# A change to a kernel

A Trainium2 kernel in raw Bass. Each change is traced through the code before it is run; then its result is given, and at the end why.

## The inputs

The reference program's inputs, by name, type and shape:

~~~text
L0_attn_a_x: float32 [8, 1024, 128]
L0_attn_a_Wqkv: float32 [384, 128]
L0_attn_a_bqkv: float32 [384]
L0_attn_a_gq: float32 [128]
L0_attn_a_gk: float32 [128]
L0_attn_a_Wout: float32 [128, 128]
L0_attn_a_bout: float32 [128]
L0_attn_a_gout: float32 [128]
L0_attn_b_time_decay: float32 [128]
L0_attn_b_time_first: float32 [128]
L0_attn_b_time_mix_k: float32 [1, 1, 128]
L0_attn_b_time_mix_v: float32 [1, 1, 128]
L0_attn_b_time_mix_r: float32 [1, 1, 128]
L0_attn_b_Wk: float32 [128, 128]
L0_attn_b_Wv: float32 [128, 128]
L0_attn_b_Wr: float32 [128, 128]
L0_attn_b_Wo: float32 [128, 128]
L0_ffn_Wr: float32 [8, 128]
L0_ffn_br: float32 [8]
L0_ffn_Wl1: float32 [8, 128, 512]
L0_ffn_bl1: float32 [8, 512]
L0_ffn_Wl2: float32 [8, 256, 128]
L0_ffn_bl2: float32 [8, 128]
L0_ffn_biases_N: float32 [8]
~~~

## The kernel

This version passes the check below. Parts that the changes do not touch are left out, as marked.

~~~python
from contextlib import ExitStack
import concourse.bass as bass
from concourse import mybir
F32 = mybir.dt.float32
F32R = mybir.dt.float32r
BF16 = mybir.dt.bfloat16
I32 = mybir.dt.int32
U32 = mybir.dt.uint32
ALU = mybir.AluOpType
ACT = mybir.ActivationFunctionType
AX = mybir.AxisListType
P = 128
BATCH, SEQ, D = 8, 1024, 128
TOKENS = BATCH * SEQ
TPC = 4
CHUNK = TPC * P
HALVES = SEQ // CHUNK
CHUNKS = TOKENS // CHUNK
TILES = TOKENS // P
HEADS, DH = 16, 8
NE, TOPK, HID = 8, 2, 256
HCH = HID // P
ROW_W = D + 2
NO_RESULT = TOKENS * TOPK
REGION = TOKENS + P
STEP = 8
XTILES = -(-(TOKENS * TOPK // P + NE - 1) // STEP) * STEP
LOADED = XTILES + STEP
RES_W = D + HEADS
BT = HALVES * TPC
RING = 4
LN_EPS, RMS_EPS, LIN_EPS = 1e-5, 1.1920929e-07, 1e-6
NO_PAST = -1e38
B_QKV, B_OUT = 0, 3 * D
# ... lines 35 to 41 left out
K_TILE = K_PART + 1
# ... lines 43 to 45 left out
def program(nc, x, cosine, sine, consts, w_qkv, w_out, g_qk, g_qk_swapped, g_out, bias_cols, w_router,
            router_rows, w_up, w_down, channel, w_k, w_v, w_r, w_o, out):
    with ExitStack() as ctx:
        def sb(name, shape, dt=F32):
            return ctx.enter_context(nc.sbuf_tensor(name, shape, dt))
        def sem(name):
            return ctx.enter_context(nc.semaphore(name))
        def sem2(name):
            return [sem(f"{name}{c}") for c in range(HALVES)]
# ... lines 55 to 57 left out
        x3_dram = dram("x3_dram", [TOKENS, D])
# ... lines 59 to 71 left out
        rope_c = sb("rope_c", [P, SEQ // P, 2 * D])
        rope_s = sb("rope_s", [P, SEQ // P, 2 * D])
# ... lines 74 to 92 left out
        halves = lambda name, shape, dt=F32: [sb(f"{name}{c}", shape, dt) for c in range(HALVES)]
        xin = halves("xin", [P, TPC, D])
        xold = halves("xold", [P, TPC, D])
        xsum = xold
        xmid = halves("xmid", [P, TPC, D])
        xres = halves("xres", [P, TPC, D])
        hmix = halves("hmix", [P, TPC, D])
        hffn = halves("hffn", [P, TPC, ROW_W])
        stats = halves("stats", [P, TPC, 6])
# ... lines 102 to 107 stand in the diff
        rstd2 = halves("rstd2_", [P, TPC])
        hffn_t = halves("hffn_t", [P, CHUNK])
        qkv = halves("qkv", [P, TPC, 3 * D + 1])
        rotated = halves("rotated", [P, TPC, 2 * D])
        rope2 = sb("rope2", [P, TPC, 2 * D])
        num = sb("num", [P, 1 + SEQ])
# ... lines 114 to 119 stand in the diff
        qk_rstd = halves("qk_rstd", [P, 2, TPC])
        state = sb("state", [P, RES_W])
        den_a = halves("den_a", [P, TPC, HEADS])
        rden = halves("rden", [P, TPC, HEADS])
        out_sum = halves("out_sum", [P, TPC])
        out_dev = halves("out_dev", [P, TPC])
        out_rstd = halves("out_rstd", [P, TPC])
# ... lines 127 to 130 left out
        top_f = sb("top_f", [P, BT, TOPK])
        onehot = sb("onehot", [P, BT, TOPK, NE])
# ... lines 133 to 144 left out
        past, past_j = (flat(rotated[i])[:, 0:(NE - 1) * LOADED].rearrange("p (e t) -> p e t", e=NE - 1) for i in range(2))
        cos_sb, sin_sb = (flat(rotated[i]).rearrange("p (t d) -> p t d", d=D) for i in range(2))
        top_all = sb("top_all", [P, TILES])
        gate_w = sb("gate_w", [P, TILES, TOPK])
        gate_sum = sb("gate_sum", [P, TILES])
        gate_all = sb("gate_all", [P, TILES, TOPK])
        count = sb("count", [P, NE])
# ... lines 152 to 154 left out
        cum = sb("cum", [P, NE])
        cum_rows = sb("cum_rows", [P, NE])
        jump = sb("jump", [P, NE])
        tail_f = sb("tail_f", [P, NE])
# ... lines 159 to 165 stand in the diff
        xtile = [sb(f"xtile{i}", [P, ROW_W]) for i in range(STEP)]
        result_row = [sb(f"result_row{i}", [P, 1], I32) for i in range(STEP)]
        ytile = [sb(f"ytile{i}", [P, D]) for i in range(STEP)]
# ... lines 169 to 175 stand in the diff
        y_b, e_r = (rope_s[:, i * TPC:(i + 1) * TPC, :].rearrange("p j n -> p (j n)") for i in range(2))
        gap, ev = (a[:].rearrange("p j n -> p (j n)") for a in rotated)
        gap_past = rope2[:].rearrange("p j n -> p (j n)")
        rwkv = squares[:].rearrange("p a j n -> p (a j n)")
# ... lines 180 to 186 stand in the diff
        with nc.sbuf_tensor("expo", [P, 4, SEQ], F32) as expo:
# ... lines 188 to 193 stand in the diff
        tiles4 = lambda a: a.rearrange("p (j n) -> p j n", j=TPC)
        ps_half = [bank[0], bank[1]]
        ps_small = bank[2]
        ps_vk = bank[3]
# ... lines 198 to 208 left out
        consts_in, weights_in, rope_in, experts_in = sem("consts_in"), sem("weights_in"), sem("rope_in"), sem("experts_in")
        bias_in, split_out, rows_in, rows_zero = sem("bias_in"), sem("split_out"), sem("rows_in"), sem("rows_zero")
        dve_step, act_step = sem("dve_step"), sem("act_step")
        setup_done, split_done = sem("setup_done"), sem("split_done")
        x_loaded, xold_loaded, x_stored = sem2("x_loaded"), sem2("xold_loaded"), sem2("x_stored")
        var_ready, dev_ready, h_ready, h_turned, ht_ready = (
            sem2("var_ready"), sem2("dev_ready"), sem2("h_ready"), sem2("h_turned"), sem2("ht_ready"))
        qkv_done, qkv_taken, qkdev_ready, qkrstd_ready, rotated_ready = (
            sem("qkv_done"), sem("qkv_taken"), sem2("qkdev_ready"), sem2("qkrstd_ready"), sem2("rotated_ready"))
        kf_ready, qf_ready, qf_turned, qft_ready = sem2("kf_ready"), sem2("qf_ready"), sem2("qf_turned"), sem2("qft_ready")
# ... lines 219 to 224 stand in the diff
        place_ready = sem("place_ready")
        queued = sem2("queued")
        seen_ready, count_ready, tail_ready, tails_queued = (
            sem("seen_ready"), sem("count_ready"), sem("tail_ready"), sem("tails_queued"))
        table_ready, gate_in, gate_exp = sem("table_ready"), sem("gate_in"), sem("gate_exp")
        xtile_in = [sem(f"xtile_in{i}") for i in range(STEP)]
        hi_ready, lo_ready = sem("hi_ready"), sem("lo_ready")
        xhi_ready, xlo_ready = sem("xhi_ready"), sem("xlo_ready")
        xtile_turned, up_ready, silu_ready, gated_ready = (
            sem("xtile_turned"), sem("up_ready"), sem("silu_ready"), sem("gated_ready"))
        gated_turned, gatedt_ready, y_ready, ytile_ready = (
            sem("gated_turned"), sem("gatedt_ready"), sem("y_ready"), sem("ytile_ready"))
        y_stored = [sem(f"y_stored{i}") for i in range(STEP)]
        results_in, place_taken = sem2("results_in"), sem("place_taken")
        gates_ready, gate_taken, weighted, first_added, xsum_ready = (
            sem("gates_ready"), sem("gate_taken"), sem2("weighted"), sem2("first_added"), sem2("xsum_ready"))
        k_ready, v_ready, r_ready = sem("k_ready"), sem("v_ready"), sem("r_ready")
        past_expo, past_ex, now_expo, gap_ready, now_ex, er_ready = (
            sem("past_expo"), sem("past_ex"), sem("now_expo"), sem("gap_ready"), sem("now_ex"), sem("er_ready"))
# ... lines 244 to 249 stand in the diff
            return dram_ap[bass.ds(chunk * CHUNK, CHUNK), :].rearrange("(j p) d -> p j d", p=P)
        FIRST, SECOND = 0, 1
        N_TURN, N_UP, N_GATE, N_GTURN, N_BACK = (XTILES + ahead for ahead in (5, 3, 2, 1, 0))
        SCATTERS = 16 * TPC * TOPK
# ... lines 254 to 277 left out
        def _(sp):
            sp.dma_start(bias_sb[:], bias_cols).then_inc(bias_in, 16)
            for c in range(HALVES):
                sp.dma_start(xin[c][:], rows(x, c)).then_inc(x_loaded[c], 16)
            for group, loaded in ((FIRST_USED, consts_in), (ROPE, rope_in), (WEIGHTS, weights_in)):
                for dst, src in group:
                    sp.dma_start(dst, src).then_inc(loaded, 16)
            for c in range(HALVES):
                sp.dma_start(xold[c][:], rows(x, c)).then_inc(xold_loaded[c], 16)
            for dst, src in EXPERTS:
                sp.dma_start(dst, src).then_inc(experts_in, 16)
            def load_results(chunk, dst, loaded):
                rows_of = result_dram[bass.ds(chunk * (CHUNK * TOPK), CHUNK * TOPK), :]
                sp.dma_start(dst.rearrange("p (j k) d -> p j k d", k=TOPK),
                             rows_of.rearrange("(j p k) d -> p j k d", p=P, k=TOPK)).then_inc(loaded, 16)
            def store(c, m, dst, row):
                sp.wait_ge(xres_ready[c], m)
                sp.dma_start(rows(dst, row * HALVES + c), xres[c][:]).then_inc(x_stored[c], 16)
            def tails(f):
                sp.wait_ge(tail_ready, f + 1)
                for e in range(NE):
                    row = sp.value_load(tail_i[0:1, e:e + 1], min_val=0, max_val=NE * REGION - P)
                    sp.dma_start(queue_dram[bass.ds(row, P), :], tail_rows[:]).then_inc(tails_queued, 16)
            def experts(f):
                tails(f)
                for c in range(HALVES):
                    sp.wait_ge(queued[c], 16 + SCATTERS * BATCH * (f + 1))
                sp.wait_ge(tails_queued, 16 * NE * (f + 1))
                sp.wait_ge(table_ready, f + 1)
                def load(t, i):
                    row = sp.value_load(tile_row[0:1, bass.ds(t, 1)], min_val=0, max_val=NE * REGION - P)
                    sp.dma_start(xtile[i][:], queue_dram[bass.ds(row, P), :]).then_inc(xtile_in[i], 16)
                for t in range(STEP):
                    load(t, t)
                with sp.Fori(0, XTILES // STEP) as n:
                    for i in range(STEP):
                        sp.wait_ge(gated_ready, n * STEP + (i + 1 + f * N_GATE))
                        load(n * STEP + (i + STEP), i)
                for i in range(STEP):
                    sp.wait_ge(xtile_in[i], 16 * (LOADED // STEP) * (f + 1))
                    sp.wait_ge(y_stored[i], 16 * (N_BACK // STEP * (f + 1) + 1))
# ... lines 319 to 321 left out
            def next_residual(m):
                for c in range(HALVES):
                    store(c, m, x1_dram, m - 1)
                    sp.dma_start(xold[c][:], rows(x, m * HALVES + c)).then_inc(xold_loaded[c], 16)
            for c in range(HALVES):
                sp.wait_ge(h_ready[c], 1)
                sp.dma_start(xin[c][:], rows(x, HALVES + c)).then_inc(x_loaded[c], 16)
            with sp.Fori(1, BATCH - 1) as m:
                for c in range(HALVES):
                    sp.wait_ge(h_ready[c], m + 1)
                    sp.dma_start(xin[c][:], rows(x, m * HALVES + (HALVES + c))).then_inc(x_loaded[c], 16)
                next_residual(m)
            next_residual(BATCH - 1)
            for c in range(HALVES):
                store(c, BATCH, x1_dram, BATCH - 1)
                sp.wait_ge(x_stored[c], 16 * (BATCH + 1))
                sp.dma_start(xin[c][:], rows(x1_dram, c)).then_inc(x_loaded[c], 16)
            experts(FIRST)
            def load_sums(m):
                for c in range(HALVES):
                    sp.wait_ge(xsum_ready[c], m)
                    sp.dma_start(xin[c][:], rows(x1_dram, m * HALVES + c)).then_inc(x_loaded[c], 16)
                    load_results(m * HALVES + c, back_x[c], results_in[c])
            load_sums(1)
            with sp.Fori(BATCH + 1, 2 * BATCH - 1) as m:
                load_sums(m - (BATCH - 1))
                for c in range(HALVES):
                    store(c, m, x3_dram, m - (1 + BATCH))
            for c in range(HALVES):
                store(c, 2 * BATCH - 1, x3_dram, BATCH - 2)
            for c in range(HALVES):
# ... lines 353 to 361 stand in the diff
            for i in range(RING):
                load_final(i, i)
            with sp.Fori(1, CHUNKS // RING) as n:
                for i in range(RING):
                    sp.wait_ge(final_ready, n * RING + (i + 1 - RING))
                    load_final(i, n * RING + i)
                    store_final(i, n * RING + (i - RING))
            for i in range(RING):
                sp.wait_ge(final_ready, CHUNKS - RING + i + 1)
                store_final(i, CHUNKS - RING + i)
            for i in range(RING):
                sp.wait_ge(out_stored[i], 16 * (CHUNKS // RING + 1))
        @block.gpsimd
        def _(pool):
            def scatter(m):
                pool.wait_ge(place_ready, m)
                pool.sem_inc(place_taken, 1)
                for c in range(HALVES):
                    for j in range(TPC):
                        for k in range(TOPK):
                            at = (c * TPC + j) * TOPK + k
                            nc.gpsimd.indirect_dma_start(
                                queue_dram, bass.IndirectOffsetOnAxis(ap=place_i[:, at:at + 1], axis=0),
                                hffn[c][:, j, :], None).then_inc(queued[c], 16)
# ... lines 386 to 400 left out
            for c in range(HALVES):
                pool.dma_start(queue_dram[bass.ds((c + 1) * REGION - 1, 1), :], tail_rows[0:1, :]).then_inc(queued[c], 16)
# ... lines 403 to 409 left out
            def combine(c, m):
# ... lines 411 to 413 left out
                nc.gpsimd.tensor_tensor(xsum[c][:], xin[c][:], y[:, :, 0, :], ALU.add).then_inc(first_added[c], 1)
                pool.wait_ge(first_added[c], m)
                nc.gpsimd.tensor_tensor(xsum[c][:], xsum[c][:], y[:, :, 1, :], ALU.add).then_inc(xsum_ready[c], 1)
            def next_sums(m):
                for c in range(HALVES):
                    pool.wait_ge(xold_copied[c], m)
                    pool.wait_ge(h_ready[c], m + BATCH)
# ... lines 421 to 432 left out
        def _(act):
# ... lines 434 to 437 left out
            def settle(ins):
                step[0] += 1
                ins.then_inc(act_step, 1)
                act.wait_ge(act_step, step[0])
# ... lines 442 to 447 stand in the diff
            def empty_qkv(m, tiles):
                for tile in tiles:
                    c, j = divmod(tile, TPC)
                    act.wait_ge(qkv_done, m * BT + (tile + 1 - BT))
                    nc.scalar.activation(qkv[c][:, j, 0:3 * D], ps_qkv[j % 2][:, 0:3 * D], ACT.Copy).then_inc(qkv_taken, 1)
            def norms(c, m):
                act.wait_ge(qkv_taken, m * BT + ((c + 1) * TPC - BT))
                for half in range(2):
                    for j in range(TPC):
                        last = nc.scalar.activation(squares[:, half, j, :], qkv[c][:, j, half * D:(half + 1) * D], ACT.Square,
                                                    accum_out=sumsq[c][:, half, j:j + 1])
                settle(last)
                nc.scalar.activation(qk_dev[c][:], sumsq[c][:], ACT.Sqrt, bias=rms_eps[:, 0:1], scale=1.0 / D).then_inc(qkdev_ready[c], 1)
            def out_norms(c, m):
                act.wait_ge(out_ready[c], m)
                for j in range(TPC):
                    last = nc.scalar.activation(out_squares[:, j, :], tiles4(ps_half[c])[:, j, :], ACT.Square,
                                                accum_out=out_sum[c][:, j:j + 1])
                settle(last)
                nc.scalar.activation(out_dev[c][:], out_sum[c][:], ACT.Sqrt, bias=rms_eps[:, 0:1], scale=1.0 / D).then_inc(outdev_ready[c], 1)
            def scale_relu(c, m):
                act.wait_ge(rotated_ready[c], m)
                act.wait_ge(qkrstd_ready[c], m)
                for half, dst, ready in ((1, kf[c], kf_ready[c]), (0, qf[c], qf_ready[c])):
                    for j in range(TPC):
                        last = nc.scalar.activation(dst[:, j, :], rotated[c][:, j, half * D:(half + 1) * D], ACT.Relu,
                                                    scale=qk_rstd[c][:, half, j:j + 1])
                    last.then_inc(ready, 1)
            def attention(done, turned, ahead):
# ... lines 477 to 482 left out
                        copy_turned(c, done, attn_turned, ps_half[c], attn_t[c][:], attnt_ready)
                if turned is not None:
                    copy_turned(0, turned, qf_turned, ps_turn[0], qf_t[0][:], qft_ready)
                    scale_relu(1, turned)
# ... lines 487 to 492 stand in the diff
                if turned is not None:
                    copy_turned(1, turned, qf_turned, ps_turn[1], qf_t[1][:], qft_ready)
                if ahead is not None:
                    for c in both:
                        copy_turned(c, ahead, h_turned, ps_turn[c], hmix_t[c][:], ht_ready)
                    empty_qkv(ahead, range(0, BT - 2))
                if done is not None:
                    for c in both:
                        deviations(c, done, var2_ready, moment2, dev2, dev2_ready)
                if ahead is not None:
                    empty_qkv(ahead, range(BT - 2, BT))
# ... lines 504 to 530 left out
            def weigh(y, g, done):
                for at in range(TPC * TOPK):
                    last = nc.scalar.activation(y[:, at, :], y[:, at, :], ACT.Copy, scale=g[:, at:at + 1])
                last.then_inc(done, 1)
            def weight(m):
                nc.scalar.activation(gate[:].rearrange("p (j k) -> p j k", k=TOPK),
                                     gate_all[:, bass.ds(m * BT - BT, BT), :], ACT.Copy).then_inc(gate_taken, 1)
                act.wait_ge(gate_taken, m)
                for c in range(HALVES):
                    act.wait_ge(results_in[c], m * 16)
                    weigh(back_x[c], gate[:, c * TPC * TOPK:(c + 1) * TPC * TOPK], weighted[c])
                act.wait_ge(weighted[HALVES - 1], m)
            def weight_final(n):
                nc.scalar.activation(gate4[:].rearrange("p (j k) -> p j k", k=TOPK),
# ... lines 545 to 556 stand in the diff
            def keep_sums(m):
                for c in range(HALVES):
                    act.wait_ge(xsum_ready[c], m)
                    nc.scalar.activation(xmid[c][:], xsum[c][:], ACT.Copy).then_inc(xold_copied[c], 1)
            def exponentials(m):
# ... lines 562 to 565 left out
                nc.scalar.activation(expo[:, 1, :], gap, ACT.Relu, scale=-1.0).then_inc(gap_ready, 1)
                act.wait_ge(gap_ready, m)
                nc.scalar.activation(expo[:, 0:2, :], expo[:, 0:2, :], ACT.Exp, scale=-1.0).then_inc(now_ex, 1)
                act.wait_ge(r_ready, m)
                nc.scalar.activation(e_r, ps_r, ACT.Exp, scale=-1.0).then_inc(er_ready, 1)
            def mixing(m, ahead, weighed):
                both = range(HALVES)
                if ahead:
                    way_in(m + 1)
                if weighed:
# ... lines 576 to 581 stand in the diff
                    keep_sums(m - (BATCH - 1))
                    exponentials(m - (BATCH - 1))
            attention(None, None, 1)
            attention(None, 1, 2)
            with act.Fori(1, BATCH - 1) as m:
# ... lines 587 to 607 left out
        def _(pe):
            def turn(dst, src):
                for j in range(TPC):
                    last = nc.tensor.transpose(dst[:, j * P:(j + 1) * P], src[:, j, 0:D], ident)
                return last
            def bias(dst, column, width, stop):
                return nc.tensor.matmul(dst, ones_bf[:], bias_rows[:, bass.ds(column, width)], start=False, stop=stop)
            def read_state(m):
                pe.wait_ge(state_ready, m)
                for c in range(HALVES):
                    pe.wait_ge(qft_ready[c], m)
                    for j in range(TPC):
                        q = qf_t[c][:, j * P:(j + 1) * P]
                        nc.tensor.matmul(tiles4(ps_half[c])[:, j, :], q, state[:, 0:D], start=True, stop=True)
                        last = nc.tensor.matmul(ps_den[c][:, j, :], q, state[:, D:RES_W], start=True, stop=True)
                last.then_inc(res_ready, 1)
            def project_qkv(m):
                for tile in range(BT):
# ... lines 626 to 630 left out
                    dst = ps_qkv[j % 2][:, 0:3 * D]
                    nc.tensor.matmul(dst, hmix_t[c][:, j * P:(j + 1) * P], wqkv_sb[:], start=True, stop=False)
                    bias(dst, B_QKV, 3 * D, True).then_inc(qkv_done, 1)
            def keys_values(c, m):
                pe.wait_ge(kf_ready[c], m)
                for j in range(TPC):
                    last = nc.tensor.matmul(ps_vk[:, 0:D + 1], kf[c][:, j, :], qkv[c][:, j, 2 * D:3 * D + 1],
                                            start=(c == 0 and j == 0), stop=(c == HALVES - 1 and j == TPC - 1))
                if c == HALVES - 1:
                    last.then_inc(vk_ready, 1)
            def project_out(c, m):
                pe.wait_ge(attnt_ready[c], m)
                for j in range(TPC):
                    dst = tiles4(ps_half[c])[:, j, :]
                    nc.tensor.matmul(dst, attn_t[c][:, j * P:(j + 1) * P], wout_sb[:], start=True, stop=False)
                    last = bias(dst, B_OUT, D, True)
                last.then_inc(out_ready[c], 1)
            def turn_for_router(c, m):
                pe.wait_ge(h2_ready[c], m)
                turn(ps_half[c], hffn[c]).then_inc(h2_turned[c], 1)
            def scores(m):
                for c in range(HALVES):
                    pe.wait_ge(h2t_ready[c], m)
                    for j in range(TPC):
                        last = nc.tensor.matmul(ps_score[:, c * TPC + j, :], hffn_t[c][:, j * P:(j + 1) * P], wrouter_sb[:],
                                                start=True, stop=True)
                last.then_inc(score_ready, 1)
# ... lines 658 to 665 left out
            def attention(done, turned, ahead):
# ... lines 667 to 682 left out
                if ahead is not None:
                    for c in both:
                        pe.wait_ge(h_ready[c], ahead)
                        if turned is not None:
                            pe.wait_ge(qft_ready[c], turned)
                        turn(ps_turn[c], hmix[c]).then_inc(h_turned[c], 1)
# ... lines 689 to 700 left out
            def experts(f):
                def turn_gated(t, i):
                    pe.wait_ge(gated_ready, t + (2 + f * N_GATE))
                    at = (i + 1) % 2
                    for h in range(HCH):
                        last = nc.tensor.transpose(ps_gt[at][:, h * P:(h + 1) * P], gated[at][:, h * P:(h + 1) * P], ident)
                    last.then_inc(gated_turned, 1)
                def up(t, i, e):
# ... lines 709 to 714 left out
                    bias(ps_up[at], e * (2 * HID) + B_UP, 2 * HID, True).then_inc(up_ready, 1)
                def turn_x(t, i):
                    slot = (i + 5) % STEP
                    pe.wait_ge(xtile_in[slot], round_of(t + 5, i + 5, f * (LOADED // STEP)))
                    nc.tensor.transpose(ps_xt[(i + 5) % 2][:, 0:P], xtile[slot][:, 0:D], ident).then_inc(xtile_turned, 1)
                def down(t, i, e):
# ... lines 721 to 725 left out
                    bias(y, e * D + B_DOWN, D, True).then_inc(y_ready, 1)
# ... lines 727 to 743 left out
            def turn_in(m):
                for c in range(HALVES):
                    pe.wait_ge(h_ready[c], m)
                    if c:
                        pe.wait_ge(ht_ready[0], m)
                    turn(ps_turn3, hmix[c]).then_inc(h_turned[c], 1)
            def project(dst, i):
                for c in range(HALVES):
                    part = dst[:, c * CHUNK:(c + 1) * CHUNK]
                    nc.tensor.matmul(part, wnow_sb[:, i, :], hseq[:, 1 + c * CHUNK:1 + (c + 1) * CHUNK], start=True, stop=False)
                    last = nc.tensor.matmul(part, wpast_sb[:, i, :], hseq[:, c * CHUNK:(c + 1) * CHUNK], start=False, stop=True)
# ... lines 755 to 779 left out
            for c in range(HALVES):
                pe.wait_ge(h_ready[c], 1)
                turn(ps_turn[c], hmix[c]).then_inc(h_turned[c], 1)
# ... lines 783 to 803 left out
        def _(dve):
# ... lines 805 to 808 left out
            def mark(ins):
                step[0] += 1
                ins.then_inc(dve_step, 1)
                return step[0]
            def need(count):
                dve.wait_ge(dve_step, count)
            def settle(ins):
                need(mark(ins))
# ... lines 817 to 826 left out
            def moments(src, stats, moment, ready):
                counted = []
                for c in both:
                    for j in range(TPC):
                        last = nc.vector.bn_stats(stats[c][:, j, :], src[c][:, j, :])
                    counted.append(mark(last))
                for c in both:
                    need(counted[c])
# ... lines 835 to 858 stand in the diff
                settle(nc.vector.tensor_tensor(biased[:], score[:], rows_sb[:, None, NE:2 * NE].to_broadcast([P, BT, NE]), ALU.add))
                nc.vector.tensor_copy(score_all[:, bass.ds(at, BT), :], score[:])
                for j in range(BT):
                    last = nc.vector.max(top8[:, j, :], biased[:, j, :])
                settle(last)
                for j in range(BT):
                    last = nc.vector.max_index(top_at[:, j, :], top8[:, j, :], biased[:, j, :])
                settle(last)
                settle(nc.vector.tensor_copy(top_f[:], top_at[:, :, 0:TOPK]))
                settle(nc.vector.tensor_tensor(
                    onehot[:], top_f[:, :, :, None].to_broadcast([P, BT, TOPK, NE]),
                    k_sb[:, None, None, K_IOTA:K_IOTA + NE].to_broadcast([P, BT, TOPK, NE]), ALU.is_equal))
                nc.vector.tensor_tensor(member[:], onehot[:, :, 0, :], onehot[:, :, 1, :], ALU.add).then_inc(member_ready, 1)
# ... lines 872 to 874 left out
            def place(m):
# ... lines 876 to 878 left out
                nc.vector.tensor_tensor(seen[:], seen[:], seen_new[:], ALU.add).then_inc(seen_ready, 1)
# ... lines 880 to 882 left out
            def plan(f):
# ... lines 884 to 887 left out
                nc.vector.tensor_scalar(tail_f[:], count[:], k_sb[:, K_PART:K_PART + 1], None, ALU.add)
                settle(nc.vector.tensor_scalar(count_i[:], count[:], float(P - 1), None, ALU.add))
                nc.vector.tensor_tensor(tail_f[:], tail_f[:], k_sb[:, K_REGION:K_REGION + NE], ALU.add)
# ... lines 891 to 893 left out
                settle(nc.vector.tensor_tensor_scan(cum[:], ones8[:], ntile[:], 0.0, ALU.mult, ALU.add))
                nc.vector.tensor_scalar(cum_rows[:], cum[:], float(P), None, ALU.mult)
                nc.vector.tensor_scalar(jump[:], ntile[:], -float(P), float(REGION), ALU.mult, ALU.add)
                settle(nc.vector.tensor_scalar(last_row[:], count[:, NE - 1:NE], float((NE - 1) * REGION), None, ALU.add))
                tile_at = k_sb[:, K_TILE:K_TILE + LOADED]
                shape = [P, NE - 1, LOADED]
                settle(nc.vector.tensor_tensor(past, tile_at[:, None, :].to_broadcast(shape),
# ... lines 901 to 909 stand in the diff
                dve.wait_ge(gate_exp, f + 1)
                if f == FIRST:
                    nc.vector.tensor_scalar(w_sb[:], exp_decay[:], -1.0, None, ALU.mult)
                settle(nc.vector.tensor_tensor(big, onehot_all[:], small_a[:, :, None, :].to_broadcast([P, TILES, TOPK, NE]), ALU.mult))
                settle(nc.vector.tensor_reduce(gate_w[:], big, AX.X, ALU.add))
                settle(nc.vector.tensor_tensor(gate_sum[:], gate_w[:, :, 0], gate_w[:, :, 1], ALU.add))
                settle(nc.vector.reciprocal(gate_sum[:], gate_sum[:]))
                nc.vector.tensor_tensor(gate_all[:], gate_w[:], gate_sum[:, :, None].to_broadcast([P, TILES, TOPK]), ALU.mult).then_inc(gates_ready, 1)
# ... lines 918 to 922 left out
            def experts(f):
                def place_rows(t, i):
                    slot = (i + 2) % STEP
                    dve.wait_ge(xtile_in[slot], round_of(t + 2, i + 2, f * (LOADED // STEP)))
# ... lines 927 to 929 left out
                def gate(t, i):
                    dve.wait_ge(silu_ready, t + (3 + f * N_UP))
                    nc.vector.tensor_tensor(gated[i % 2][:], silu[i % 2][:], ps_up[i % 2][:, HID:2 * HID], ALU.mult).then_inc(gated_ready, 1)
# ... lines 933 to 938 left out
            def invert_norms(m):
                for c in both:
                    dve.wait_ge(qkdev_ready[c], m)
                    nc.vector.reciprocal(qk_rstd[c][:], qk_dev[c][:]).then_inc(qkrstd_ready[c], 1)
            def rotate(c, m):
# ... lines 944 to 948 left out
                for r in range(2):
                    last = nc.vector.tensor_tensor(o[:, :, :, r], a[:, :, :, 1 - r], s[:, :, :, r], ALU.mult)
                settle(last)
                nc.vector.tensor_tensor(rotated[c][:], rotated[c][:], rope2[:], ALU.add).then_inc(rotated_ready[c], 1)
                dve.wait_ge(rotated_ready[c], m)
            def divide(m):
# ... lines 955 to 960 left out
                for c in both:
                    need(settled[c])
                    nc.vector.tensor_tensor(heads(attn[c][:]), heads(tiles4(ps_half[c])),
                                            rden[c][:, :, :, None].to_broadcast([P, TPC, HEADS, DH]), ALU.mult).then_inc(attn_ready[c], 1)
            def residual(m):
                scaled = []
                for c in both:
                    dve.wait_ge(outdev_ready[c], m)
                    settle(nc.vector.reciprocal(out_rstd[c][:], out_dev[c][:]))
                    for j in range(TPC):
                        last = nc.vector.scalar_tensor_tensor(onorm[c][:, j, :], tiles4(ps_half[c])[:, j, :], out_rstd[c][:, j:j + 1],
                                                              gout_sb[:], ALU.mult, ALU.mult)
                    scaled.append(mark(last))
                for c in both:
# ... lines 975 to 977 left out
                    nc.vector.tensor_tensor(xres[c][:], onorm[c][:], xold[c][:], ALU.add).then_inc(xres_ready[c], 1)
                for c in both:
                    dve.wait_ge(xres_ready[c], m)
                moments(xres, stats2, moment2, var2_ready)
            def attention(done, turned, ahead):
# ... lines 983 to 986 left out
                    divide(done)
                if turned is not None:
                    rotate(1, turned)
                if ahead is not None:
# ... lines 991 to 997 stand in the diff
                if turned is not None:
                    dve.wait_ge(vk_ready, turned)
                    nc.vector.tensor_tensor(state[:, 0:D], ps_vk[:, 0:D], k_sb[:, K_BLOCK:K_BLOCK + P], ALU.mult)
                    nc.vector.tensor_scalar(state[:, D:RES_W], k_sb[:, K_HEAD:K_HEAD + HEADS], ps_vk[:, D:D + 1], None, ALU.mult).then_inc(state_ready, 1)
                if ahead is not None:
                    rotate(0, ahead)
                if done is not None:
                    choose(done, FIRST)
                    place(done)
            def way_in_moments(m):
# ... lines 1008 to 1015 stand in the diff
                settle(nc.vector.tensor_tensor_scan(top[:, after], w_sb[:].to_broadcast([P, SEQ]), ps_k, top[:, 0:1], ALU.add, ALU.max))
                settle(nc.vector.scalar_tensor_tensor(gap_past, top[:, before], w_sb[:, 0:1], ps_k, ALU.add, ALU.subtract))
                nc.vector.tensor_scalar(expo[:, 2, :], gap_past, 0.0, None, ALU.min)
                nc.vector.tensor_scalar(expo[:, 3, :], gap_past, -1.0, 0.0, ALU.mult, ALU.min).then_inc(past_expo, 1)
                nc.vector.scalar_tensor_tensor(gap, ps_k, ch_sb[:, V_FIRST:V_FIRST + 1], top[:, before],
                                               ALU.add, ALU.subtract).then_inc(now_expo, 1)
                dve.wait_ge(now_expo, row)
            def states(row):
                dve.wait_ge(past_ex, row)
                dve.wait_ge(v_ready, row)
                settle(nc.vector.tensor_tensor(ev, expo[:, 3, :], ps_v, ALU.mult))
                return (mark(nc.vector.tensor_tensor_scan(num[:, after], expo[:, 2, :], ev, num[:, 0:1], ALU.mult, ALU.add)),
                        mark(nc.vector.tensor_tensor_scan(den[:, after], expo[:, 2, :], expo[:, 3, :], den[:, 0:1], ALU.mult, ALU.add)))
            def outputs(row, num_done, den_done):
# ... lines 1030 to 1036 left out
                nc.vector.tensor_tensor(y_num, y_num, y_b, ALU.add)
                need(den_done)
                settle(nc.vector.tensor_tensor(y_den, y_den, expo[:, 1, :], ALU.add))
                dve.wait_ge(er_ready, row)
                settle(nc.vector.scalar_tensor_tensor(y_den, e_r, 1.0, y_den, ALU.add, ALU.mult))
                for c in both:
                    part = slice(c * CHUNK, (c + 1) * CHUNK)
                    settle(nc.vector.reciprocal(y_den[:, part], y_den[:, part]))
                    nc.vector.tensor_tensor(rwkv[:, part], y_num[:, part], y_den[:, part], ALU.mult).then_inc(rwkv_ready[c], 1)
            def mixing(m, ahead):
                begin()
                if ahead:
# ... lines 1049 to 1055 stand in the diff
                    dve.wait_ge(xold_copied[c], m - BATCH)
                    dve.wait_ge(x_stored[c], m * 16)
                    nc.vector.tensor_tensor(xres[c][:], tiles4(ps_half[c]), xmid[c][:], ALU.add).then_inc(xres_ready[c], 1)
# ... lines 1059 to 1065 stand in the diff
                place(m)
            begin()
            for c in both:
                dve.wait_ge(x_loaded[c], 16)
            moments(xin, stats, moment, var_ready)
            nc.vector.memset(ones_bf[:], 1.0)
            nc.vector.memset(tail_rows[:, 0:D], 0.0)
            nc.vector.memset(tail_rows[:, D + 1:ROW_W], -1.0)
            for c in both:
                nc.vector.memset(qkv[c][:, :, 3 * D:3 * D + 1], 1.0)
# ... lines 1076 to 1082 stand in the diff
                for table, src, g in ((rope_c, cos_sb, gqk_sb), (rope_s, sin_sb, gqks_sb)):
                    last = nc.vector.tensor_tensor(table[:, :, cols], src, g[:, None, cols].to_broadcast([P, SEQ // P, D]), ALU.mult)
            settle(last)
            rotate(0, 1)
            dve.wait_ge(weights_in, 16 * len(WEIGHTS))
            settle(nc.vector.tensor_scalar(mix_left[:], ch_sb[:, V_MIXK:V_MIXR + 1], -1.0, 1.0, ALU.mult, ALU.add))
            for i in range(3):
                nc.vector.tensor_scalar(wnow_sb[:, i, :], wkvr_sb[:, i, :], ch_sb[:, V_MIXK + i:V_MIXK + i + 1], None, ALU.mult)
                nc.vector.tensor_scalar(wpast_sb[:, i, :], wkvr_sb[:, i, :], mix_left[:, i:i + 1], None, ALU.mult)
            nc.vector.memset(ones8[:], 1.0)
            nc.vector.memset(hseq[:, 0:1], 0.0)
            nc.vector.memset(top[:, 0:1], NO_PAST)
            nc.vector.memset(num[:, 0:1], 0.0)
            nc.vector.memset(den[:, 0:1], 0.0)
# ... lines 1097 to 1099 left out
            for i in range(RING):
                dve.sem_inc(out_stored[i], 16)
            attention(None, 1, 2)
            with dve.Fori(1, BATCH - 1) as m:
                attention(m, m + 1, m + 2)
            attention(BATCH - 1, BATCH, None)
            attention(BATCH, None, None)
            plan(FIRST)
# ... lines 1108 to 1128 stand in the diff
    from concourse.bass_utils import run_bass_kernel_spmd
    def wide(v):
        return np.ascontiguousarray(np.broadcast_to(v.reshape(1, -1), (P, v.size)))
    def dense(a):
# ... lines 1133 to 1177 left out
~~~

## The check

Each version is built for the chip and then run in the instruction-level simulator with its race detector on. The run must end, and the outputs must be finite and agree with the reference within bounds. A version can fail by a data race, a semaphore race, a deadlock, NaN or inf, wrong values, a read of memory that it has not written, or a refusal by the build. The simulator fills memory that was never written with NaN and refuses most reads of bytes that still belong to an earlier tile. The race detector takes semaphore waits and drains, with what follows from them, as order. Queue order serves between TensorE's matmuls and transposes, except in the row-tile case below; on another engine it does not order a compute instruction's write after an earlier compute instruction's read, whatever the distance. It also counts as data races, when nothing orders them, two engines on one PSUM bank and 32-partition quadrant, reads included; two matmuls from different row tiles of one tiling mode into one bank and quadrant; and two Pool instructions in which different Q7 cores both read or both write the same 16 partitions, the cores being counted from each operand's start partition. A wait on an engine's compute instruction covers its earlier compute instructions. Most reads of SBUF or PSUM bytes last written under another tensor's name are refused, padding included.

## Change 1, to the kernel above

~~~diff
--- before.py
+++ after.py
@@ -102,6 +102,8 @@
         moment = halves("moment", [P, TPC, 2])
         dev = halves("dev", [P, TPC])
         rstd = halves("rstd", [P, TPC])
+        shift = halves("shift", [P, TPC])
+        shift2 = halves("shift2_", [P, TPC])
         stats2 = halves("stats2_", [P, TPC, 6])
         moment2 = halves("moment2_", [P, TPC, 2])
         dev2 = halves("dev2_", [P, TPC])
@@ -114,6 +116,7 @@
         den = sb("den", [P, 1 + SEQ])
         kf, onorm = ([a[:, 1 + c * CHUNK:1 + (c + 1) * CHUNK].rearrange("p (j d) -> p j d", d=D) for c in range(HALVES)]
                      for a in (num, den))
+        out_squares = sb("out_squares", [P, TPC, D])
         squares = sb("squares", [P, 2, TPC, D])
         sumsq = halves("sumsq", [P, 2, TPC])
         qk_dev = halves("qk_dev", [P, 2, TPC])
@@ -159,7 +162,7 @@
         tail_i = sb("tail_i", [P, NE], I32)
         last_row = sb("last_row", [P, 1])
         expert_all = sb("expert_all", [P, LOADED])
-        row_f = sb("row_f", [1, LOADED])
+        row_f = out_squares[:].rearrange("p j n -> p (j n)")[0:1, 0:LOADED]
         row_g = sb("row_g", [1, LOADED])
         tile_row = sb("tile_row", [1, LOADED], I32)
         tile_expert = sb("tile_expert", [1, LOADED], I32)
@@ -169,7 +172,7 @@
         back_x = [qkv[c][:].rearrange("p j n -> p (j n)")[:, 0:TPC * TOPK * D].rearrange("p (m d) -> p m d", d=D) for c in range(HALVES)]
         gate = sb("gate", [P, BT * TOPK])
         gate4 = sb("gate4", [P, RING * TPC * TOPK])
-        final_x, final_out = xin + xres, xsum + xmid
+        final_out = xsum + xmid
         hseq = sb("hseq", [P, 1 + SEQ])
         top = sb("top", [P, 1 + SEQ])
         y_num, y_den = (rope_c[:, i * TPC:(i + 1) * TPC, :].rearrange("p j n -> p (j n)") for i in range(2))
@@ -180,7 +183,6 @@
         hmix_t = halves("hmix_t", [P, CHUNK])
         qf, attn = halves("qf", [P, TPC, D]), halves("attn", [P, TPC, D])
         qf_t, attn_t = halves("qf_t", [P, CHUNK]), halves("attn_t", [P, CHUNK])
-        out_squares = sb("out_squares", [P, TPC, D])
         pair2 = lambda name, shape, dt: [sb(f"{name}{i}", shape, dt) for i in range(2)]
         xt_parts = pair2("xt_parts", [P, 2, P], F32R)
         silu, gated, gated_t = (pair2(name, [P, HID], F32) for name in ("silu", "gated", "gated_t"))
@@ -188,6 +190,10 @@
             pass
         up_lo = sb("up_lo", [P, NE * 2 * HID], F32R)
         up_raw = expo[:].rearrange("p a n -> p (a n)")
+        final_x = ([a.rearrange("p (j d) -> p j d", d=D) for t in (rope_c, rope_s) for a in
+                    (t[:].rearrange("p j n -> p (j n)")[:, i * CHUNK:(i + 1) * CHUNK] for i in range(TPC))]
+                   + [a[:, 1 + i * CHUNK:1 + (i + 1) * CHUNK].rearrange("p (j d) -> p j d", d=D)
+                      for a in (hseq, top, num, den) for i in range(HALVES)])
         final_y = back_x + [expo[:, i, :].rearrange("p (m d) -> p m d", d=D) for i in range(2)]
         banks = ctx.enter_context(nc.psum_tensor("banks", [P, 8, CHUNK], F32))
         bank = [banks[:, i, :] for i in range(8)]
@@ -219,6 +225,7 @@
         vk_ready, state_ready, res_ready = sem("vk_ready"), sem("state_ready"), sem("res_ready")
         attn_ready, attn_turned, attnt_ready = sem2("attn_ready"), sem2("attn_turned"), sem2("attnt_ready")
         out_ready, outdev_ready, xres_ready = sem2("out_ready"), sem2("outdev_ready"), sem2("xres_ready")
+        scale_ready, scale2_ready = sem2("scale_ready"), sem2("scale2_ready")
         var2_ready, dev2_ready, h2_ready, h2_turned, h2t_ready = (
             sem2("var2_ready"), sem2("dev2_ready"), sem2("h2_ready"), sem2("h2_turned"), sem2("h2t_ready"))
         score_ready, member_ready, rank_ready = sem("score_ready"), sem("member_ready"), sem("rank_ready")
@@ -244,6 +251,7 @@
         xold_copied = sem2("xold_copied")
         rwkv_ready, mixed_ready = sem2("rwkv_ready"), sem2("mixed_ready")
         final_in, out_stored = ([sem(f"{name}{i}") for i in range(RING)] for name in ("final_in", "out_stored"))
+        final_x_in = sem("final_x_in")
         final_weighted, final_first, final_ready = sem("final_weighted"), sem("final_first"), sem("final_ready")
         block = ctx.enter_context(nc.Block())
         def rows(dram_ap, chunk):
@@ -353,9 +361,10 @@
                 store(c, 2 * BATCH, x3_dram, BATCH - 1)
                 sp.wait_ge(x_stored[c], 16 * (2 * BATCH + 1))
             sp.dma_start(up_raw, w_up).then_inc(experts_in, 16)
+            for chunk in range(CHUNKS):
+                sp.dma_start(final_x[chunk], rows(x3_dram, chunk)).then_inc(final_x_in, 16)
             experts(SECOND)
             def load_final(i, chunk):
-                sp.dma_start(final_x[i][:], rows(x3_dram, chunk)).then_inc(final_in[i], 16)
                 load_results(chunk, final_y[i], final_in[i])
             def store_final(i, chunk):
                 sp.dma_start(rows(out, chunk), final_out[i][:]).then_inc(out_stored[i], 16)
@@ -442,6 +451,11 @@
             def deviations(c, m, var, moment, dev, ready):
                 act.wait_ge(var[c], m)
                 nc.scalar.activation(dev[c][:], moment[c][:, :, 1], ACT.Sqrt, bias=ln_eps[:, 0:1]).then_inc(ready[c], 1)
+            def normalise(c, m, ready, src, rstd, shift, dst, normed):
+                act.wait_ge(ready[c], m)
+                for j in range(TPC):
+                    last = nc.scalar.activation(dst[c][:, j, 0:D], src[c][:, j, :], ACT.Identity, bias=shift[c][:, j:j + 1], scale=rstd[c][:, j:j + 1])
+                last.then_inc(normed[c], 1)
             def copy_turned(c, m, done, src, dst, ready):
                 act.wait_ge(done[c], m)
                 nc.scalar.activation(dst, src, ACT.Copy).then_inc(ready[c], 1)
@@ -487,6 +501,8 @@
                 if ahead is not None:
                     for c in both:
                         deviations(c, ahead, var_ready, moment, dev, dev_ready)
+                    for c in both:
+                        normalise(c, ahead, scale_ready, xin, rstd, shift, hmix, h_ready)
                 if done is not None:
                     for c in both:
                         out_norms(c, done)
@@ -545,12 +561,14 @@
                                      gate_all[:, bass.ds(n * (RING * TPC) - RING * TPC, RING * TPC), :], ACT.Copy).then_inc(gate_taken, 1)
                 act.wait_ge(gate_taken, n + BATCH)
                 for i in range(RING):
-                    act.wait_ge(final_in[i], n * (2 * 16))
+                    act.wait_ge(final_in[i], n * 16)
                     weigh(final_y[i], gate4[:, i * TPC * TOPK:(i + 1) * TPC * TOPK], final_weighted)
                 act.wait_ge(final_weighted, n * RING)
             def way_in(m):
                 for c in range(HALVES):
                     deviations(c, m, var_ready, moment, dev, dev_ready)
+                for c in range(HALVES):
+                    normalise(c, m, scale_ready, xsum, rstd, shift, hmix, h_ready)
                 for c in range(HALVES):
                     act.wait_ge(h_turned[c], m)
                     nc.scalar.activation(hseq[:, 1 + c * CHUNK:1 + (c + 1) * CHUNK], ps_turn3, ACT.Copy).then_inc(ht_ready[c], 1)
@@ -576,6 +594,9 @@
                     weight(m - (BATCH - 2))
                 for c in both:
                     deviations(c, m, var2_ready, moment2, dev2, dev2_ready)
+                for c in both:
+                    act.wait_ge(queued[c], m * SCATTERS + (16 - SCATTERS))
+                    normalise(c, m, scale2_ready, xres, rstd2, shift2, hffn, h2_ready)
                 for c in both:
                     copy_turned(c, m, h2_turned, ps_half[c], hffn_t[c][:], h2t_ready)
                 if ahead:
@@ -835,24 +856,34 @@
                     for j in range(TPC):
                         last = nc.vector.bn_aggr(moment[c][:, j, :], stats[c][:, j, :])
                     last.then_inc(ready[c], 1)
-            def normalise(m, src, moment, dev_ready, dev, rstd, dst, ready):
+            def scales(m, moment, dev_ready, dev, rstd, shift, ready):
                 inverted = []
                 for c in both:
                     dve.wait_ge(dev_ready[c], m)
                     inverted.append(mark(nc.vector.reciprocal(rstd[c][:], dev[c][:])))
                 for c in both:
                     need(inverted[c])
+                    nc.vector.scalar_tensor_tensor(shift[c][:], moment[c][:, :, 0], -1.0, rstd[c][:], ALU.mult, ALU.mult).then_inc(ready[c], 1)
+            def scales_in(m):
+                scales(m, moment, dev_ready, dev, rstd, shift, scale_ready)
+            def scales_for_experts(m):
+                scales(m, moment2, dev2_ready, dev2, rstd2, shift2, scale2_ready)
+            def normalise_for_experts(m):
+                inverted = []
+                for c in both:
+                    dve.wait_ge(dev2_ready[c], m)
+                    inverted.append(mark(nc.vector.reciprocal(rstd2[c][:], dev2[c][:])))
+                for c in both:
+                    dve.wait_ge(queued[c], m * SCATTERS + (16 - SCATTERS))
+                    need(inverted[c])
                     for j in range(TPC):
-                        last = nc.vector.tensor_scalar(dst[c][:, j, 0:D], src[c][:, j, :], moment[c][:, j, 0:1], rstd[c][:, j:j + 1],
+                        last = nc.vector.tensor_scalar(hffn[c][:, j, 0:D], xres[c][:, j, :], moment2[c][:, j, 0:1], rstd2[c][:, j:j + 1],
                                                        ALU.subtract, ALU.mult)
-                    last.then_inc(ready[c], 1)
-            def normalise_for_experts(m):
-                for c in both:
-                    dve.wait_ge(queued[c], m * SCATTERS + (16 - SCATTERS))
-                normalise(m, xres, moment2, dev2_ready, dev2, rstd2, hffn, h2_ready)
+                    last.then_inc(h2_ready[c], 1)
             def choose(m, f):
                 at = m * BT - (1 + f * BATCH) * BT
                 for c in both:
+                    dve.wait_ge(queued[c], m * SCATTERS + (16 - SCATTERS))
                     nc.vector.tensor_copy(hffn[c][:, :, D], k_sb[:, bass.ds(at + (K_TOKEN + c * TPC), TPC)])
                 dve.wait_ge(score_ready, m)
                 settle(nc.vector.tensor_tensor(score[:], ps_score, rows_sb[:, None, 0:NE].to_broadcast([P, BT, NE]), ALU.add))
@@ -901,9 +932,9 @@
                                                cum_rows[:, 0:NE - 1, None].to_broadcast(shape), ALU.is_ge))
                 settle(nc.vector.tensor_tensor(past_j[0:1], past[0:1], jump[0:1, 0:NE - 1, None].to_broadcast([1, NE - 1, LOADED]), ALU.mult))
                 nc.vector.tensor_reduce(expert_all[:], past.rearrange("p e t -> p t e"), AX.X, ALU.add)
-                settle(nc.vector.tensor_reduce(row_f[:], past_j[0:1].rearrange("p e t -> p t e"), AX.X, ALU.add))
+                settle(nc.vector.tensor_reduce(row_f, past_j[0:1].rearrange("p e t -> p t e"), AX.X, ALU.add))
                 nc.vector.tensor_copy(tile_expert[:], expert_all[0:1, :])
-                settle(nc.vector.tensor_tensor(row_g[:], row_f[:], tile_at[0:1], ALU.add))
+                settle(nc.vector.tensor_tensor(row_g[:], row_f, tile_at[0:1], ALU.add))
                 nc.vector.tensor_scalar(tile_row[:], row_g[:], last_row[0:1, :], None, ALU.min).then_inc(table_ready, 1)
                 settle(nc.vector.tensor_reduce(top_all[:], score_all[:], AX.X, ALU.max))
                 nc.vector.tensor_tensor(small_a, score_all[:], top_all[:, :, None].to_broadcast([P, TILES, NE]), ALU.subtract).then_inc(gate_in, 1)
@@ -991,7 +1022,7 @@
                     for c in both:
                         dve.wait_ge(x_loaded[c], ahead * 16)
                     moments(xin, stats, moment, var_ready)
-                    normalise(ahead, xin, moment, dev_ready, dev, rstd, hmix, h_ready)
+                    scales_in(ahead)
                 if done is not None:
                     residual(done)
                     normalise_for_experts(done)
@@ -1008,8 +1039,6 @@
                 for c in both:
                     dve.wait_ge(xsum_ready[c], m - BATCH)
                 moments(xsum, stats, moment, var_ready)
-            def way_in_rows(m):
-                normalise(m, xsum, moment, dev_ready, dev, rstd, hmix, h_ready)
             before, after = slice(0, SEQ), slice(1, 1 + SEQ)
             def exponents(row):
                 dve.wait_ge(k_ready, row)
@@ -1049,7 +1078,7 @@
                     way_in_moments(m + 1)
                 scans = states(m - BATCH)
                 if ahead:
-                    way_in_rows(m + 1)
+                    scales_in(m + 1)
                 outputs(m - BATCH, *scans)
                 for c in both:
                     dve.wait_ge(mixed_ready[c], m - BATCH)
@@ -1059,7 +1088,7 @@
                 for c in both:
                     dve.wait_ge(xres_ready[c], m)
                 moments(xres, stats2, moment2, var2_ready)
-                normalise_for_experts(m)
+                scales_for_experts(m)
                 if ahead:
                     exponents(m - (BATCH - 1))
                 choose(m, SECOND)
@@ -1076,7 +1105,7 @@
             dve.wait_ge(consts_in, 16 * len(FIRST_USED))
             nc.vector.tensor_scalar(tail_rows[:, D:D + 1], k_sb[:, K_PART:K_PART + 1], float(NO_RESULT), None, ALU.add)
             nc.vector.tensor_copy(tri_bf[:], k_sb[:, K_TRI:K_TRI + P]).then_inc(setup_done, 1)
-            normalise(1, xin, moment, dev_ready, dev, rstd, hmix, h_ready)
+            scales_in(1)
             dve.wait_ge(rope_in, 16 * len(ROPE))
             for half in range(2):
                 cols = slice(half * D, (half + 1) * D)
@@ -1108,21 +1137,22 @@
             experts(FIRST)
             begin()
             way_in_moments(BATCH + 1)
-            way_in_rows(BATCH + 1)
+            scales_in(BATCH + 1)
             exponents(1)
             with dve.Fori(BATCH + 1, 2 * BATCH) as m:
                 mixing(m, True)
             mixing(2 * BATCH, False)
             plan(SECOND)
             experts(SECOND)
-            with dve.Fori(1, CHUNKS // RING + 1) as n:
-                for i in range(RING):
-                    y = final_y[i].rearrange("p (j k) d -> p j k d", k=TOPK)
-                    dve.wait_ge(out_stored[i], n * 16)
-                    dve.wait_ge(final_weighted, n * RING + (i + 1 - RING))
-                    nc.vector.tensor_tensor(final_out[i][:], final_x[i][:], y[:, :, 0, :], ALU.add).then_inc(final_first, 1)
-                    dve.wait_ge(final_first, n * RING + (i + 1 - RING))
-                    nc.vector.tensor_tensor(final_out[i][:], final_out[i][:], y[:, :, 1, :], ALU.add).then_inc(final_ready, 1)
+            dve.wait_ge(final_x_in, 16 * CHUNKS)
+            for chunk in range(CHUNKS):
+                n, i = divmod(chunk, RING)
+                y = final_y[i].rearrange("p (j k) d -> p j k d", k=TOPK)
+                dve.wait_ge(out_stored[i], (n + 1) * 16)
+                dve.wait_ge(final_weighted, chunk + 1)
+                nc.vector.tensor_tensor(final_out[i][:], final_x[chunk], y[:, :, 0, :], ALU.add).then_inc(final_first, 1)
+                dve.wait_ge(final_first, chunk + 1)
+                nc.vector.tensor_tensor(final_out[i][:], final_out[i][:], y[:, :, 1, :], ALU.add).then_inc(final_ready, 1)
 def kernel(**inputs):
     import numpy as np
     import concourse.bacc as bacc
~~~

### Trace

1. The hunks in order.
 - Lines 102 and 114–186: new `shift`, `shift2`. `out_squares` is declared earlier.
 - Line 159: `row_f` becomes a view of `out_squares`.
 - Lines 169 and 188: `final_x` becomes sixteen views of `rope_c`, `rope_s`, `hseq`, `top`, `num`, `den`.
 - Lines 219 and 244: new semaphores `scale_ready`, `scale2_ready` (two each) and `final_x_in`.
 - Line 353: all sixteen `x3_dram` chunks are loaded before `experts(SECOND)`. `load_final` loads only results.
 - ACT: new `normalise`, called in `attention`, `way_in` and `mixing`. `final_in` now counts 16 per round.
 - DVE: `normalise` becomes `scales`, with `scales_in` and `scales_for_experts`. `normalise_for_experts` keeps the old form. `choose` waits on `queued`.
 - DVE: call sites are replaced, and the final loop is unrolled with `final_x[chunk]`.

2. Views and shapes. `rope_c` is [128, 8, 256], so 2048 elements flat and four pieces of 512; `rope_s` gives four more. The four 1025-wide tensors give two pieces each from column 1. That makes 8 + 8 = 16, equal to `CHUNKS`. Each piece rearranges to [P, 4, 128]. `LOADED` is 136 + 8 = 144, and `out_squares` has 512 elements per partition, so `row_f` fits. Growth is four small tiles against one 144-element row removed.

3. Is `row_f` in `out_squares` racing with ACT's squares? ACT writes `out_squares` in `out_norms`, settles, then increments `outdev_ready`. DVE passes `dve.wait_ge(outdev_ready[c], m)` in `residual` for m = 8 before `plan(FIRST)`. The printed second phase has no `out_norms`. The reading of `row_f` follows a `settle` of its write. Nothing is open here.

4. ACT's arithmetic: `ACT.Identity` with `scale=rstd`, `bias=shift`, and shift = mean × −1 × rstd, gives (x − mean) × rstd. The Trainium skill states that an ACTIVATE computes func(scale · in + bias), with per-partition pointers allowed for both. The operands are [P, 1] SBUF slices and the tiles are SBUF, so they are legal.

5. First phase, `hmix` and its inputs.
 - Start: DVE `scales_in(1)` waits for `dev_ready` at 1, which ACT's `deviations(c, 1, ...)` supplies. It then raises `scale_ready` to 1, and ACT's `normalise(c, 1, ...)` waits for 1. `h_ready` reaches 1.
 - m = 2, `attention(None, 1, 2)`: `scales_in(2)` takes `scale_ready` to 2 and the wait is for 2.
 - m = 8: the value is 8 and the wait is for 8.
 - Second phase, m = 9: `scales_in(BATCH + 1)` takes it to 9, and `way_in(9)` waits for 9. The count stays level with m because `scales_in` has run for every m from 1.

6. Can ACT overwrite `hmix` while TensorE still transposes the earlier one? ACT's `copy_turned(c, ahead, h_turned, ...)` of the previous step waited for that transpose before the next `normalise`. Can DVE overwrite `rstd` or `shift` under ACT's read? DVE's reciprocal for m + 1 follows `dev_ready` at m + 1, issued by ACT after `normalise` of m, and a wait on an engine's compute instruction covers its earlier compute instructions. Can `bn_aggr` overwrite `moment` under DVE's own read for `shift`? The next moments wait for `x_loaded`, which SP issues only after `h_ready`, itself after `scale_ready`. In the second phase `xsum_ready` plays that part through `pool.wait_ge(h_ready[c], m + BATCH)`. All three are ordered.

7. Does ACT block DVE in `attention`? ACT runs `deviations`, `normalise`, then `out_norms`; DVE runs `moments`, `scales_in`, then `residual`. DVE's scaling needs only `dev_ready`, already issued, and `residual` needs `outdev_ready`, issued after `normalise` ends. No cycle forms there.

8. Now the experts' normalisation. In the first phase `attention` still calls `normalise_for_experts(done)`, whose body increments `h2_ready` through `last.then_inc(h2_ready[c], 1)` and names neither `shift2` nor `scale2_ready`. For m = 1 to 8 `h2_ready` goes 1 to 8 and `scale2_ready` stays 0.

9. Second phase, first trip, m = 9. DVE's `mixing(9, True)` calls `scales_for_experts(9)`, that is `scales(m, moment2, dev2_ready, dev2, rstd2, shift2, scale2_ready)`. It waits for `dev2_ready` at 9, which is level because that semaphore counted in both phases. Its `.then_inc(ready[c], 1)` takes `scale2_ready[c]` from 0 to 1. On ACT, `mixing` runs `normalise(c, m, scale2_ready, xres, rstd2, shift2, hffn, h2_ready)`, which opens with `act.wait_ge(ready[c], m)`. Is m absolute there? `deviations(c, m, var2_ready, ...)` beside it uses the same m, `var2_ready` stands at 9 then, and `keep_sums(m - (BATCH - 1))` subtracts the offset explicitly. So ACT waits for 9 with the value at 1.

10. Can something else lift `scale2_ready` by 8? The name is new, so every use lies in the diff: its declaration, the DVE alias in `scales_for_experts`, and the ACT wait. No `sem_inc` on it appears; the only printed DVE `sem_inc` is for `out_stored`. Lines left out are unchanged and cannot name it. `scales_for_experts` is called only in `mixing`, whose eight trips would lift the value at most to 8, still below the first wait of 9.

11. Does DVE run its remaining trips anyway? After `scales_for_experts(9)` it reaches `exponents` and `choose(9, SECOND)`. The latter waits for `score_ready` at 9. `scores` waits for `h2t_ready` at 9, which ACT produces in `copy_turned(c, m, h2_turned, ...)` placed after the blocked `normalise`; `turn_for_router` also needs `h2_ready` at 9, an increment of that blocked `normalise`. DVE therefore stops at or before `score_ready` with `scale2_ready` at 1, and ACT never moves.

12. The remaining places. The `final_x` loads follow `x_stored` at 17 per half, after the last mixing, so the last uses of the printed views lie behind `xres_ready`. Lines 133–144, which define `big` and other names, are left out, so whether `plan(SECOND)` touches those bytes cannot be settled. The final loop's counts agree: `final_weighted` chunk + 1, `out_stored` 16(n + 1), `final_in` 16 per round. `h2_ready` changes its incrementing engine after 8, behind the phase change.

13. Weighing. The wait for 9 on a semaphore that has reached 1 is independent of the schedule and is met in the first mixing trip, ahead of the `final_x` loads. The first phase shows no earlier fault. The forecast is a run that stops with ACT on `scale2_ready`, DVE on `score_ready` or earlier, and the other engines behind them.

Verdict before the run: it deadlocks (chance of passing: 3 in 100).

### Result

The version deadlocked.

~~~text
DeadlockException: Deadlock detected!
simulate(): machine quiescent with 46 timeline(s) still parked — deadlock:
  core 0 I-1413: parked on SemWait { wait: SyncWait { sync_type: semaphore, id: 234, ant_name: Some("xold_copied0"), wait_mode: sem_ge_reg, wait_value: None, wait_reg: Some("Pool_tmp_1409") }, receive_overhead_ns: 8 }
  core 0 I-2281: parked on SemWait { wait: SyncWait { sync_type: semaphore, id: 161, ant_name: Some("scale2_ready0"), wait_mode: sem_ge_reg, wait_value: None, wait_reg: Some("Activation_Activation___fori_2211_i_snap_2214") }, receive_overhead_ns: 8 }
  core 0 I-3618: parked on SemWait { wait: SyncWait { sync_type: semaphore, id: 167, ant_name: Some("h2_ready0"), wait_mode: sem_ge_reg, wait_value: None, wait_reg: Some("PE_PE___fori_3577_i_snap_3580") }, receive_overhead_ns: 29 }
[cut]
~~~

## Trying a fix

Steps 9 and 10 found it: ACT's parked wait on `scale2_ready0` needs 9 where DVE supplies 1. `h2_ready0` (PE) and `xold_copied0` (Pool) wait behind ACT. The wait must count from the second phase, where alone `scales_for_experts` runs. The message is cut there.

~~~diff
--- before.py
+++ after.py
@@ -597,5 +597,5 @@
                 for c in both:
                     act.wait_ge(queued[c], m * SCATTERS + (16 - SCATTERS))
-                    normalise(c, m, scale2_ready, xres, rstd2, shift2, hffn, h2_ready)
+                    normalise(c, m - BATCH, scale2_ready, xres, rstd2, shift2, hffn, h2_ready)
                 for c in both:
                     copy_turned(c, m, h2_turned, ps_half[c], hffn_t[c][:], h2t_ready)
~~~

Inside `normalise` the number serves only the wait, so ACT waits for 1 to 8 while DVE raises `scale2_ready` to 1 to 8; `h2_ready` still continues to 9 and beyond. `rstd2` and `shift2` are rewritten only after the next `dev2_ready`. The remaining risk lies in what the deadlock hid: the early `final_x` loads may overlap left-out views such as `big` in `plan(SECOND)`. A pass is more likely than not. Chance of passing: 74 in 100.

The patched version passed the check.

The run confirms that one offset in the count lets both phases end with right values; the patched version was not run on a chip. It cures the fault and gives up nothing of the change: ACT keeps the normalising and no wait is added. The doubt about the early `final_x` loads and left-out views such as `big` did not show in this run, but no run tested that hunk alone.

## Why change 1 failed

The rule comes from the code: on a semaphore that is not cleared, a wait's count is measured from the first increment of that semaphore, not from the loop's index. Before the change `normalise_for_experts` served both phases and waited for `dev2_ready`, which counts in both, so the absolute m was right.

A chip would hang too: the Trainium skill's page on debugging hangs names unsatisfiable semaphore waits as a usual cause (not run).

The trace in hindsight. Steps 8 to 10 decided it, and they hold: eight trips could lift `scale2_ready` only to 8, below even the first wait. Recounted: 4 + 4 + 8 = 16 views for `CHUNKS` = 16; `LOADED` = 136 + 8 = 144; `scale_ready` is level with m at 9; `x_stored` reaches 16 × 17 before the preload.

Step 11's stop of DVE at `score_ready` or earlier is not in the printed part of the message. Step 12 left `plan(SECOND)` and the preloaded views open because of left-out lines; the patched version keeps those loads unchanged and passes, which settles that doubt for the check only.

To carry over. When a handshake moves to a new semaphore that is raised in only one phase, compare the wait's first count with the increments made by then, instead of reusing the absolute index of neighbouring semaphores that count in both phases.
